# A change to a kernel

A Trainium2 kernel in raw Bass. Each change is traced through the code before it is run; then its result is given, and at the end why.

## The inputs

From the reference program:

~~~python
kernel_name = 'mk_gnn_resnorm_d1_gnn_r8_ec00a8'
~~~

The reference program's inputs, by name, type and shape:

~~~text
x: float32 [6250, 128]
src: int32 [200000]
dst: int32 [200000]
edge_attr_128: float32 [200000, 128]
L0_gnn_Wq: float32 [8, 128, 16]
L0_gnn_Wk: float32 [8, 128, 16]
L0_gnn_Wv: float32 [8, 128, 16]
L0_gnn_Wke: float32 [8, 128, 16]
L0_gnn_Wve: float32 [8, 128, 16]
L0_gnn_gq: float32 [8, 16]
L0_gnn_bq: float32 [8, 16]
L0_gnn_gk: float32 [8, 16]
L0_gnn_bk: float32 [8, 16]
L0_gnn_gv: float32 [8, 16]
L0_gnn_bv: float32 [8, 16]
L0_gnn_gke: float32 [8, 16]
L0_gnn_bke: float32 [8, 16]
L0_gnn_gve: float32 [8, 16]
L0_gnn_bve: float32 [8, 16]
L0_gnn_relk_W: float32 [32, 16]
L0_gnn_relk_b: float32 [16]
L0_gnn_relk_g: float32 [16]
L0_gnn_relk_beta: float32 [16]
L0_gnn_relv_W: float32 [32, 16]
L0_gnn_relv_b: float32 [16]
L0_gnn_relv_g: float32 [16]
L0_gnn_relv_beta: float32 [16]
L0_gnn_z_W: float32 [16, 16]
L0_gnn_z_b: float32 [16]
L0_gnn_z_g: float32 [16]
L0_gnn_z_beta: float32 [16]
~~~

## The kernel

This version passes the check below. Parts that the changes do not touch are left out, as marked.

~~~python
import numpy as np
import concourse.bass as bass
from concourse import mybir
from contextlib import ExitStack
P = 128
N, E, F, H, D = 6250, 200000, 128, 8, 16
C = D - 1
HC = H * C
TILES = 4
GE = TILES * P
GROUPS = -(-E // GE)
KT = -(-E // (P * P))
# ... lines 13 to 16 left out
BLOCKS = -(-N // P)
# ... lines 18 to 20 left out
AW = 2 * F
# ... lines 22 to 31 left out
BATCH = 3
# ... lines 33 to 36 left out
FB = 4
ONES = 0x3F803F80
UNROLL = 12
PEEL = 24
STORE_LAG = 12
def edge_attention(nc, a, out):
    f32, bf16, i32, u32 = mybir.dt.float32, mybir.dt.bfloat16, mybir.dt.int32, mybir.dt.uint32
    ctx = ExitStack()
    with ctx:
        def sb(name, shape, dt=f32):
            return ctx.enter_context(nc.sbuf_tensor(name, shape, dt))
# ... lines 48 to 60 left out
        banks = ctx.enter_context(nc.psum_tensor("banks", [P, 8, 512], f32))
        bank = [banks[:, i, :] for i in range(8)]
        ident = sb("ident", [P, P])
        eps_c = sb("eps_c", [P, 1])
# ... lines 65 to 91 left out
        sems = edges(nc, a, dict(sems=sems, table=table, q_rank=q_rank, sums_d=sums_d, qk_d=qk_d, feat_d=feat_d, banks=banks, ident=ident,
                          w_edge=w_edge, cols=cols, rank_i=rank_i, nfeat=nfeat, feat=feat, eps_c=eps_c))
        mid.close()
        tail(nc, a, dict(sems=sems, qk_d=qk_d, fresh_d=fresh_d, lse_d=lse_d, sums_d=sums_d, chain_d=chain_d, banks=banks, bank=bank, ident=ident,
# ... lines 96 to 100 left out
    def sb(self, name, shape, dt=mybir.dt.float32):
        return self.scope.enter_context(self.nc.sbuf_tensor(name, shape, dt))
# ... lines 103 to 109 left out
def start(nc, a, t):
    f32, bf16, i32, u32 = mybir.dt.float32, mybir.dt.bfloat16, mybir.dt.int32, mybir.dt.uint32
    ALU, ACT, AX = mybir.AluOpType, mybir.ActivationFunctionType, mybir.AxisListType
    banks, bank, ident, table = t["banks"], t["bank"], t["ident"], t["table"]
    ph = Phase(nc)
    sb, sem = ph.sb, ph.sem
# ... lines 116 to 278 left out
    with nc.allow_non_contiguous_dma(reason="small weight and index layouts"), nc.Block(no_gpsimd_drain=True) as block:
        @block.sync
        def _(sp):
# ... lines 282 to 290 left out
            sp.dma_start(flat(src_i[0:LOW]), parts(a["src"], 0, LOW)).then_inc(s_src, 16)
            sp.wait_ge(s_lead, 2)
            sp.dma_start(flat(src_i[LOW:KF_P]), parts(a["src"], LOW, KF_P)).then_inc(s_src, 16)
            sp.dma_start(flat(src_i[KF_P:KF_P + 1])[:, 0:rest], a["src"][whole:E].rearrange("(o e) -> o e", o=1)).then_inc(s_src, 16)
# ... lines 295 to 313 left out
            for c in range(NP + 3):
# ... lines 315 to 342 left out
                if c == ZEROS_AT:
                    sp.wait_ge(s_pool2, MASKS + 4)
                    sp.dma_start(t["q_rank"][N:N + P, :], zero_q[:]).then_inc(s_st, 16)
                    sp.dma_start(t["sums_d"][ZERO_ROW:SUM_ROWS, :].rearrange("(k p) c -> p k c", p=P), zero_s[:].unsqueeze(1).to_broadcast([P, 1 + KT, AW])).then_inc(s_st, 16)
# ... lines 347 to 358 left out
        def _(pool):
# ... lines 360 to 367 left out
            g.memset(ident[:], 0.0).then_inc(s_pool, 1)
# ... lines 369 to 383 left out
            g.memset(t["eps_c"][:], EPS).then_inc(s_pool, 1)
# ... lines 385 to 442 left out
        def _(dve):
# ... lines 444 to 465 left out
            v.tensor_tensor(out=w_c[:].rearrange("p i (h d) -> p (i h) d", d=D),
                            in0=w_all[:].rearrange("p i (h d) -> p (i h) d", d=D),
                            in1=w_mean[:].unsqueeze(2).to_broadcast([P, 5 * H, D]), op=ALU.subtract).then_inc(s_wc, 1)
# ... lines 469 to 550 left out
            v.tensor_tensor(out=zbd[:], in0=mask[:], in1=small[:, 4:4 + D].unsqueeze(1).to_broadcast([P, H, D]), op=ALU.mult).then_inc(s_mat, 1)
# ... lines 552 to 560 left out
            v.tensor_copy(out=t["beta_row"][:].rearrange("o (h d) -> o h d", d=D), in_=t["rows16"][0:1, 2, :].unsqueeze(1).to_broadcast([1, H, D])).then_inc(s_nrow, 1)
            v.tensor_copy(out=t["zb_row"][:].rearrange("o (h d) -> o h d", d=D), in_=t["rows16"][0:1, 0, :].unsqueeze(1).to_broadcast([1, H, D])).then_inc(s_nrow, 1)
            def count(k):
# ... lines 564 to 568 left out
                link(v.tensor_tensor(out=cmp4[:, 0:nb, :], in0=hits[:, bs, 0:P], in1=n_f[:, bs].unsqueeze(2).to_broadcast([P, nb, P]), op=ALU.is_lt))
                link(v.tensor_copy(out=w_of[:, bs], in_=hits[:, bs, P]))
                v.tensor_reduce(out=cnt[:, bs], in_=cmp4[:, 0:nb, :], axis=AX.X, op=ALU.add).then_inc(s_cnt, 1)
# ... lines 572 to 621 left out
            for c in range(NP + 6):
# ... lines 623 to 638 left out
                if pair(n):
                    b, nb, rows = pair(n)
                    dve.wait_ge(s_qs, n + 1)
                    v.tensor_tensor(out=q[0:rows, n % 3, 0:nb, :], in0=q[0:rows, n % 3, 0:nb, :],
                                    in1=t["q_bias"][0:rows].unsqueeze(1).to_broadcast([rows, nb, F]), op=ALU.add).then_inc(s_q, 1)
                    dve.wait_ge(s_u, n + 1)
                    v.tensor_tensor(out=tb[0:rows, n % 3, 0:nb, :], in0=tb[0:rows, n % 3, 0:nb, :],
                                    in1=t["table_bias"][0:rows].unsqueeze(1).to_broadcast([rows, nb, 2 * HC]), op=ALU.add).then_inc(s_tb, 1)
                n = c - 2
                if pair(n):
# ... lines 649 to 653 left out
                    v.tensor_tensor(out=tb[0:rows, n % 3, 0:nb, :].rearrange("p b (h c) -> p b h c", c=C),
                                    in0=second[n % 2][0:rows, 0:nb * 2 * HC].rearrange("p (b h c) -> p b h c", b=nb, c=C),
                                    in1=rstd[0:rows, n % 2, 0:nb, H:3 * H].unsqueeze(3).to_broadcast([rows, nb, 2 * H, C]), op=ALU.mult).then_inc(s_u, 1)
# ... lines 657 to 659 left out
                    v.tensor_tensor(out=q[0:rows, n % 3, 0:nb, :].rearrange("p b (h d) -> p b h d", d=D),
                                    in0=first[n % 2][0:rows, 0:nb, 3 * HC:3 * HC + F].rearrange("p b (h d) -> p b h d", d=D),
                                    in1=rstd[0:rows, n % 2, 0:nb, 0:H].unsqueeze(3).to_broadcast([rows, nb, H, D]), op=ALU.mult).then_inc(s_qs, 1)
                n = c - 1
                if pair(n):
# ... lines 665 to 668 left out
                    v.tensor_reduce(out=var[0:rows, 0:nb, :], in_=sq[0:rows, 0:nb, :].rearrange("p b (h c) -> p b h c", c=C),
                                    axis=AX.X, op=ALU.add).then_inc(s_var, 1)
# ... lines 671 to 684 left out
        def _(act):
# ... lines 686 to 702 left out
            sc_.activation(dst_x[:, :, 0:P], dst_i[:], ACT.Copy).then_inc(s_dstx, 1)
            act.wait_ge(s_src, 16 * 3)
            sc_.activation(src_f, src_i[:], ACT.Copy).then_inc(s_srcf, 1)
            act.wait_ge(s_wt, 1)
            sc_.activation(w_ct[:, 0:4, :].rearrange("p i n -> p (i n)"), bank[0], ACT.Copy).then_inc(s_wtc, 1)
            sc_.activation(w_ct[:, 4, :], bank[1][:, 0:F], ACT.Copy).then_inc(s_wtc, 1)
            act.wait_ge(s_rank, 1)
            sc_.activation(feat[:, 0, :, :], rank[:], ACT.Copy).then_inc(s_f0, 1)
            act.wait_ge(s_srct, 1)
            by_part = t["cols"][:].rearrange("e (p k) -> e k p", k=KT)
            for i in range(4):
                n = min(4, KT - 4 * i)
                sc_.activation(by_part[:, 4 * i:4 * i + n, :], src_ps[i].rearrange("e (k p) -> e k p", p=P), ACT.Copy).then_inc(s_srcc, 1)
            act.wait_ge(s_prod, 1)
            sc_.activation(t["ends_f"][:], e16_ps, ACT.Copy).then_inc(s_wev, 1)
            by_head = lambda ap: ap.rearrange("p (h k c) -> p h k c", h=H, k=2)
            halves = lambda ap: ap.rearrange("p (k h c) -> p h k c", h=H, k=2)
            sc_.activation(t["w_node"][:, 0:HC], bank[5][:, 0:HC], ACT.Copy).then_inc(s_wev, 1)
            sc_.activation(by_head(t["w_node"][:, HC:3 * HC]), halves(bank[5][:, HC:3 * HC]), ACT.Copy).then_inc(s_wev, 1)
            sc_.activation(t["w_node"][:, 3 * HC:3 * HC + F], bank[5][:, 3 * HC:3 * HC + F], ACT.Copy).then_inc(s_wev, 1)
            sc_.activation(by_head(t["w_node"][:, 3 * HC + F:NW]), halves(bank[6][:, 0:2 * HC]), ACT.Copy).then_inc(s_wev, 1)
            sc_.activation(by_head(t["table_bias"][:]), halves(bank[6][:, 2 * HC:4 * HC]), ACT.Copy).then_inc(s_wev, 1)
            sc_.activation(t["q_bias"][:], bank[2][:, P:2 * P], ACT.Copy).then_inc(s_wev, 1)
            sc_.activation(t["zfold"][:], bank[2][:, 2 * P:3 * P], ACT.Copy).then_inc(s_wev, 1)
            sc_.activation(by_head(t["w_edge"][:, 0:2 * HC]), halves(bank[7][:, 0:2 * HC]), ACT.Copy).then_inc(s_wev, 1)
            sc_.activation(by_head(t["w_edge"][:, 2 * HC:4 * HC]), halves(bank[7][:, 2 * HC:4 * HC]), ACT.Copy).then_inc(s_wev, 1)
            for c in range(NP + 5):
                n = c - 2
                if pair(n):
# ... lines 732 to 735 left out
                    sc_.activation(lnv[0:rows, 0:nb, :], var[0:rows, 0:nb, :], ACT.Ln, bias=t["eps_c"][0:rows, 0:1], scale=1.0 / D).then_inc(s_ln, 1)
# ... lines 737 to 740 left out
                    sc_.activation(rstd[0:rows, n % 2, 0:nb, :], lnv[0:rows, 0:nb, :], ACT.Exp, scale=-0.5).then_inc(s_r, 1)
# ... lines 742 to 749 left out
                if pair(n):
# ... lines 751 to 754 left out
                    sc_.activation(xt[:, n % 2, 0:nb, 0:rows], x_ps[:, 0:nb * F].rearrange("p (c n) -> p c n", c=nb)[:, :, 0:rows], ACT.Copy).then_inc(s_xc, 1)
                n = c - 4
                if pair(n):
                    b, nb, rows = pair(n)
                    act.wait_ge(s_r1, n + 1)
                    sc_.activation(qp[0:rows, b:b + nb, F:2 * F], q1[0:rows, n % 2, 0:nb, :], ACT.Copy).then_inc(s_2, 1)
                n = c - 3
                if pair(n):
# ... lines 763 to 766 left out
                    sc_.activation(qp[0:rows, b:b + nb, 0:F], q[0:rows, n % 3, 0:nb, :], ACT.Copy).then_inc(s_1, 1)
                if c == FEAT_AT:
                    act.wait_ge(s_sqr, 1)
                    sc_.activation(feat[:, 1, :, :], sq_rank, ACT.Copy).then_inc(s_f1, 1)
        @block.tensor
        def _(pe):
# ... lines 773 to 781 left out
            for i in range(5):
                at = bank[0][:, i * F:(i + 1) * F] if i < 4 else bank[1][:, 0:F]
                last = nc.tensor.transpose(at, w_c[:, i, :], ident[:])
            last.then_inc(s_wt, 1)
            pe.wait_ge(s_srcf, 1)
            for k in range(KT):
                if k == KT - 1:
                    pe.wait_ge(s_wtc, 2)
                last = nc.tensor.transpose(src_ps[k // 4][:, (k % 4) * P:(k % 4 + 1) * P], src_f[:, k, :], ident[:])
# ... lines 791 to 800 left out
            nc.tensor.transpose(locT_ps[:, 0:P], loc[:, 0, KT - 1:KT], ident[:])
            nc.tensor.transpose(locT_ps[:, P:2 * P], loc[:, 1, KT - 1:KT], ident[:]).then_inc(s_locT, 1)
            pe.wait_ge(s_relt, 1)
            pe.wait_ge(s_sm, 16 * SMALLS)
            nc.tensor.transpose(col_ps, col_in[:], ident[0:10, 0:10]).then_inc(s_colT, 1)
# ... lines 806 to 837 left out
            for c in range(NP + 1):
# ... lines 839 to 851 left out
                if pair(n):
# ... lines 853 to 856 left out
                    for c2 in range(nb):
                        last = nc.tensor.transpose(x_ps[:, c2 * F:c2 * F + rows], xb[0:rows, n % XR, c2, :], ident[0:rows, 0:rows])
# ... lines 859 to 862 left out
                    nc.tensor.matmul(lbn_ps, identx[:, 2:P + 2], lb[:, 0:BLOCKS], start=True, stop=False)
                    nc.tensor.matmul(lbn_ps, corner[:], lb[0:1, 1:BLOCKS + 1], start=False, stop=True).then_inc(s_lbn, 1)
                    pe.wait_ge(s_here, 1)
                    nc.tensor.matmul(pre_ps[:, 0:BLOCKS], tri[:], here[:], start=True, stop=True)
                    nc.tensor.matmul(pre_ps[:, BLOCKS:2 * BLOCKS], ones[:], here[:], start=True, stop=True).then_inc(s_pre, 1)
    ph.close([])
    return ph.sems
def edges(nc, a, t):
    f32, bf16, i32, u32 = mybir.dt.float32, mybir.dt.bfloat16, mybir.dt.int32, mybir.dt.uint32
    ALU, ACT, AX = mybir.AluOpType, mybir.ActivationFunctionType, mybir.AxisListType
# ... lines 873 to 879 stand in the diff
    feat = t["feat"]
    gcol = sb("e_gcol", [P, FB, BATCH * TILES], i32)
    ysq = sb("e_ysq", [P, 2, TILES, 2 * HC])
    yvar = sb("e_yvar", [P, 2, TILES, 2 * H])
    yln = sb("e_yln", [P, TILES, 2 * H])
    yr = sb("e_yr", [P, 2, TILES, 2 * H])
# ... lines 886 to 895 stand in the diff
    oh = sb("e_oh", [P, OR, TILES, P])
    agg = sb("e_agg", [P, AG, TILES, AW])
    qkt = sb("e_qkt", [P, 2, P])
    y_ps, u_ps = banks[:, 0:2, 0:4 * HC], banks[:, 2:4, 0:4 * HC]
    eat_ps, qx_ps, agg_ps, misc = banks[:, 4, :], banks[:, 5, :], banks[:, 6, :], banks[:, 7, :]
    s_ea = [sem(f"ea_loaded{i}") for i in range(EA)]
    s_ft = [sem(f"features_cols_loaded{i}") for i in range(FB)]
    s_q = [sem(f"q_loaded{i}") for i in range(QR)]
    s_ga = [sem(f"gathered{i}") for i in range(RR)]
    s_sst = [sem(f"sums_stored{i}") for i in range(AG)]
    s_qst = [sem(f"qk_stored{i}") for i in range(2)]
    s_tr, s_eat = sem("ea_transposed"), sem("eat_copied")
    s_y, s_ysq, s_yv, s_yl, s_yr = sem("y_projected"), sem("y_squared"), sem("y_summed"), sem("y_ln"), sem("y_rstd")
    s_u, s_p, s_pt, s_psq = sem("u_projected"), sem("p_scaled"), sem("rows_added"), sem("p_squared")
    s_ohtp, s_oht, s_ohp, s_oh = sem("oht_coded"), sem("oht_ready"), sem("oh_coded"), sem("oh_ready")
    s_qx, s_pq, s_z, s_zl, s_zr = sem("q_expanded"), sem("pq_ready"), sem("z_summed"), sem("z_ln"), sem("z_rstd")
    s_qk0, s_qk, s_w2, s_h, s_zw = sem("qk_dot"), sem("qk_ready"), sem("w2_ready"), sem("h_ready"), sem("z_weight")
    s_agg, s_ags = sem("summed_to_ranks"), sem("sums_copied")
    s_qkt, s_qktc, s_init = sem("qk_transposed"), sem("qkt_copied"), sem("edges_init")
    INIT = 2
    def every(eng, body, last):
        for c in range(PEEL):
            body(c, 0, False)
        turns = (GROUPS - 1 - PEEL) // UNROLL
        with eng.Fori(0, turns) as i:
            for u in range(UNROLL):
                body(PEEL + u, i, True)
        for c in range(PEEL + UNROLL * turns, last):
            body(c, 0, False)
    def use(x, i, ring):
        return (UNROLL // ring) * i + (x // ring + 1)
    def batch(x, i):
        return (UNROLL // BATCH) * i + x // BATCH
    def is_group(x, loop):
        return loop or 0 <= x < GROUPS
    nc.clear_and_free_semaphores(t["sems"])
    def is_batch_end(x, loop):
        return is_group(x, loop) and (x % BATCH == BATCH - 1 or (not loop and x == GROUPS - 1))
    def groups_in(x, loop):
        return BATCH if loop or x % BATCH == BATCH - 1 else x % BATCH + 1
    with nc.Block(no_gpsimd_drain=True) as block:
        @block.sync
        def _(sp):
            r_used = sp.alloc_register("sp_used")
            r_w = [sp.alloc_register(f"sp_first_rank{j}") for j in range(TILES)]
            def body(c, i, loop):
                if is_group(c, loop):
                    n, k = UNROLL * i + c, c % EA
                    if loop or c >= EA:
                        sp.wait_ge(s_tr, n - EA + 1)
                    if loop or c < GROUPS - 1:
# ... lines 947 to 953 left out
                    if c % BATCH == 0:
                        b, kb = batch(c, i), (c // BATCH) % FB
                        if loop or c >= BATCH * FB:
                            used = c - BATCH * (FB - 1)
                            if loop:
                                sp.reg_alu(r_used, n, BATCH * (FB - 1), ALU.subtract)
# ... lines 960 to 962 left out
                        sp.dma_start(feat[0:3, kb, :], t["feat_d"][:, bass.ds(BE * b, BE)]).then_inc(s_ft[kb], 16)
                        sp.dma_start(gcol[:, kb, :], t["cols"][:, bass.ds(BATCH * TILES * b, BATCH * TILES)]).then_inc(s_ft[kb], 16)
                x = c - 1
                if is_group(x, loop):
                    n, k = UNROLL * i + x, x % QR
                    sp.reg_load(r_w, t["rank_i"][0:1, bass.ds(TILES * n, TILES)])
                    first = [sp.snap(r_w[j], min_val=0, max_val=N) for j in range(TILES)]
                    if loop or x >= QR:
                        sp.wait_ge(s_qx, n - QR + 1)
# ... lines 972 to 974 left out
                if is_group(x, loop):
                    n, k = UNROLL * i + x, x % AG
# ... lines 977 to 979 left out
                if is_batch_end(x, loop):
                    b, kb, ng = batch(x, i), (x // BATCH) % 2, groups_in(x, loop)
                    sp.wait_ge(s_qktc, b + 1)
                    sp.dma_start(t["qk_d"][:, bass.ds(BE * b, GE * ng)].rearrange("h (t e) -> t h e", e=P), qkt[0:H * TILES * ng, kb, :]).then_inc(s_qst[kb], 16)
            every(sp, body, GROUPS + STORE_LAG)
            for k in range(AG):
                sp.wait_ge(s_sst[k], 16 * len(range(k, GROUPS, AG)))
            for k in range(2):
                sp.wait_ge(s_qst[k], 16 * len(range(k, BATCHES, 2)))
        @block.tensor
        def _(pe):
            def sums(x, i, loop, half):
                if is_group(x, loop):
                    n = UNROLL * i + x
                    if half == 0:
                        pe.wait_ge(s_h, n + 1)
                        pe.wait_ge(s_qk, n + 1)
                        pe.wait_ge(s_oh, n + 1)
                    if half or loop or x >= 1:
                        pe.wait_ge(s_ags, 2 * n + half)
                    for j in (2 * half, 2 * half + 1):
                        last = nc.tensor.matmul(agg_ps[:, (j % 2) * AW:(j % 2 + 1) * AW], oh[:, x % OR, j, :],
                                                hh[:, x % HR, j, :, :, :].rearrange("p h s d -> p (h s d)"), start=True, stop=True)
                    last.then_inc(s_agg, 1)
            def project(x, i, at, out_ps, s_out):
                for j in range(TILES):
                    last = nc.tensor.matmul(out_ps[:, j // 2, (j % 2) * 2 * HC:(j % 2 + 1) * 2 * HC], eat[:, x % 4, j * P:(j + 1) * P],
                                            t["w_edge"][:, at:at + 2 * HC], start=True, stop=True)
                last.then_inc(s_out, 1)
            def body(c, i, loop):
                x = c - 4
                if is_group(x, loop):
                    n, kb = UNROLL * i + x, (x // BATCH) % FB
                    pe.wait_ge(s_ft[kb], 32 * (i + (x // BATCH) // FB + 1))
                    if loop or x >= 2:
# ... lines 1015 to 1032 stand in the diff
                    pe.wait_ge(s_eat, n + 1)
# ... lines 1034 to 1045 stand in the diff
                    last.then_inc(s_ohp, 1)
                    pe.wait_ge(s_q[k], 64 * use(x, i, QR))
                    if loop or x >= 1:
                        pe.wait_ge(s_pq, n)
                    for j in range(TILES):
                        for part in range(3):
# ... lines 1052 to 1075 stand in the diff
                if is_group(x, loop):
                    n, k = UNROLL * i + x, x % AG
                    act.wait_ge(s_agg, 2 * n + half + 1)
                    if half == 0 and (loop or x >= AG):
                        act.wait_ge(s_sst[k], 16 * (use(x, i, AG) - 1))
                    nc.scalar.activation(agg[:, k, 2 * half:2 * half + 2, :].rearrange("p j c -> p (j c)"), agg_ps, ACT.Copy).then_inc(s_ags, 1)
            def body(c, i, loop):
                x = c - 4
                if is_group(x, loop):
                    n = UNROLL * i + x
                    act.wait_ge(s_ohtp, n + 1)
                    if loop or x >= 2:
                        act.wait_ge(s_qx, n - 1)
                    nc.scalar.activation(oht[:, x % 2, :], misc, ACT.Relu).then_inc(s_oht, 1)
                if is_group(c, loop):
                    n = UNROLL * i + c
                    act.wait_ge(s_tr, n + 1)
# ... lines 1093 to 1099 stand in the diff
                    act.wait_ge(s_pt, n + 1)
                    if loop or x >= ZR:
                        act.wait_ge(s_z, n - ZR + 1)
                    nc.scalar.activation(z[:, x % ZR, :, 0:2 * H, 0:C], p[:, k, :, :, :, 0:C].rearrange("p t h k c -> p t (h k) c"), ACT.Square).then_inc(s_psq, 1)
                x = c - 1
                if is_group(x, loop):
                    n = UNROLL * i + x
                    act.wait_ge(s_y, n + 1)
                    if loop or x >= 2:
                        act.wait_ge(s_yv, n - 1)
                    nc.scalar.activation(ysq[:, x % 2, :, :].rearrange("p (b t) c -> p b (t c)", b=2), y_ps, ACT.Square).then_inc(s_ysq, 1)
                x = c - 3
                if is_group(x, loop):
                    n = UNROLL * i + x
                    act.wait_ge(s_yv, n + 1)
                    if loop or x >= 1:
                        act.wait_ge(s_yr, n)
                    nc.scalar.activation(yln[:], yvar[:, x % 2, :, :], ACT.Ln, bias=t["eps_c"][:, 0:1], scale=1.0 / D).then_inc(s_yl, 1)
                x = c - 5
                if is_group(x, loop):
                    n = UNROLL * i + x
                    act.wait_ge(s_ohp, n + 1)
# ... lines 1122 to 1127 stand in the diff
                    act.wait_ge(s_yl, n + 1)
                    if loop or x >= 2:
                        act.wait_ge(s_p, n - 1)
                    nc.scalar.activation(yr[:, x % 2, :, :], yln[:], ACT.Exp, scale=-0.5).then_inc(s_yr, 1)
                x = c - 7
                if is_group(x, loop):
                    n = UNROLL * i + x
# ... lines 1135 to 1159 stand in the diff
            last_node = pool.alloc_register("last_node")
            nodes_less_2 = pool.to_reg(N - 2)
            def body(c, i, loop):
                x = c - 3
                if is_group(x, loop):
                    n, k, kb = UNROLL * i + x, x % RR, (x // BATCH) % FB
                    pool.wait_ge(s_ft[kb], 32 * (i + (x // BATCH) // FB + 1))
                    if loop or x >= RR:
                        pool.wait_ge(s_pt, n - RR + 1)
                    pool.reg_add(last_node, nodes_less_2, 1)
                    for j in range(TILES):
                        at = (x % BATCH) * TILES + j
                        g.indirect_dma_start(out=rows[:, k, j, :], out_offset=None, in_=table,
                                             in_offset=bass.IndirectOffsetOnAxis(ap=gcol[:, kb, at:at + 1].bitcast(u32), axis=0),
                                             bounds_check=last_node, oob_is_err=True).then_inc(s_ga[k], 16)
            every(pool, body, GROUPS + 3)
        @block.vector
        def _(dve):
            v = nc.vector
            v.memset(p[:, :, :, :, :, C:D], 1.0).then_inc(s_init, 1)
            v.memset(hh[:, :, :, :, 0, C:D], 1.0).then_inc(s_init, 1)
            dve.wait_ge(s_init, INIT)
            def body(c, i, loop):
                x = c - 5
                if is_group(x, loop):
                    n, k = UNROLL * i + x, x % PR
                    dve.wait_ge(s_ga[x % RR], 64 * use(x, i, RR))
# ... lines 1187 to 1199 stand in the diff
                    dve.wait_ge(s_pt, n + 1)
                    dve.wait_ge(s_qx, n + 1)
                    if loop or x >= ZR:
                        dve.wait_ge(s_z, n - ZR + 1)
# ... lines 1204 to 1210 stand in the diff
                    if loop or x >= HR:
                        dve.wait_ge(s_agg, 2 * (n - HR) + 2)
                        dve.wait_ge(s_qkt, batch(x - HR, i) + 1)
                    v.tensor_tensor(out=hh[:, x % HR, :, :, 1, C], in0=qk0[:], in1=z[:, x % ZR, :, 2 * H:3 * H, C], op=ALU.add).then_inc(s_qk, 1)
                x = c - 6
                if is_group(x, loop):
# ... lines 1217 to 1234 stand in the diff
                    dve.wait_ge(s_yr, n + 1)
                    dve.wait_ge(s_u, n + 1)
                    if loop or x >= PR:
                        dve.wait_ge(s_h, n - PR + 1)
                        dve.wait_ge(s_psq, n - PR + 1)
                    v.tensor_tensor(out=p[:, k, :, :, :, 0:C].rearrange("p (b t) h k c -> p b (t h k) c", b=2),
# ... lines 1241 to 1253 stand in the diff
                    n = UNROLL * i + x
                    dve.wait_ge(s_ysq, n + 1)
# ... lines 1256 to 1262 stand in the diff
    f32, bf16, i32, u32 = mybir.dt.float32, mybir.dt.bfloat16, mybir.dt.int32, mybir.dt.uint32
    ALU, ACT, AX = mybir.AluOpType, mybir.ActivationFunctionType, mybir.AxisListType
    ident, rows16, banks, bank = t["ident"], t["rows16"], t["banks"], t["bank"]
    ZG, ZBETA = 1, 2
    NSUB = 14
    SUB = CE // NSUB
    TIL = SUB // P
    HALF_E = SUB // 2
    RS, LR = 4, 2
    PARTS = [(0, 1), (1, 4), (4, 9), (9, NSUB)]
    UNITS, HALF = 2 * KT, KT * P
# ... lines 1274 to 1280 left out
    sb, sem = ph.sb, ph.sem
# ... lines 1282 to 1287 left out
    sums = sb("t_sums", [P, BLOCKS, AW])
    flat = sums[:].rearrange("p b c -> p (b c)")
# ... lines 1290 to 1328 left out
    zr, zn, yc, agt = ring(2), ring(2), ring(2), ring(2)
# ... lines 1330 to 1364 left out
        both = pair.rearrange("p k (b s f) -> p k b s f", b=2, s=2)[:, :, :, part, :]
# ... lines 1366 to 1370 left out
    with nc.allow_non_contiguous_dma(reason="rows of 512 bytes"), nc.Block(no_gpsimd_drain=True) as block:
        @block.gpsimd
        def _(pool):
# ... lines 1374 to 1385 left out
            def add_beta(n):
                if turn(n):
                    nb, rows = turn(n)
                    pool.wait_ge(s_xl[n % XBR], 16 * (n // XBR + 1))
                    g.tensor_tensor(out=xb[n % XBR][0:rows, 0:nb, :], in0=xb[n % XBR][0:rows, 0:nb, :],
                                    in1=beta_b[0:rows, :].unsqueeze(1).to_broadcast([rows, nb, F]), op=ALU.add).then_inc(s["xb"], 1)
            for k in range(KT):
                pool.wait_ge(s_cbc, k // 2 + 1)
                g.indirect_dma_start(out=t["sums_d"], out_offset=bass.IndirectOffsetOnAxis(ap=t["carry_idx"][:, k:k + 1].bitcast(u32), axis=0),
# ... lines 1395 to 1397 left out
            def gather_sums(n):
                if turn(n):
                    for b in range(NBK * n, NBK * n + turn(n)[0]):
                        g.indirect_dma_start(out=sums[:, b, :], out_offset=None, in_=t["sums_d"],
                                             in_offset=bass.IndirectOffsetOnAxis(ap=t["sum_idx"][:, b:b + 1].bitcast(u32), axis=0),
# ... lines 1403 to 1414 left out
            for n in range(TURNS):
# ... lines 1416 to 1418 left out
                for b in range(nb):
                    g.indirect_dma_start(out=lg[n % 3][:, b, :], out_offset=None, in_=t["lse_d"],
                                         in_offset=bass.IndirectOffsetOnAxis(ap=idx[:, NBK * n + b:NBK * n + b + 1].bitcast(u32), axis=0),
# ... lines 1422 to 1458 left out
        def _(dve):
# ... lines 1460 to 1471 left out
            link(v.tensor_tensor(out=ge, in0=t["end_pos"][:].unsqueeze(2).to_broadcast([P, BLOCKS, CHUNKS + 1]),
                                 in1=thr[:].unsqueeze(1).to_broadcast([P, BLOCKS, CHUNKS + 1]), op=ALU.is_ge))
            link(v.tensor_tensor(out=oc[:], in0=ge[:, :, 0:CHUNKS], in1=ge[:, :, 1:CHUNKS + 1], op=ALU.subtract))
            link(v.tensor_reduce(out=nc_[:], in_=ge[:, :, 1:CHUNKS + 1], axis=AX.X, op=ALU.add))
            link(v.scalar_tensor_tensor(out=nc_[:], in0=nc_[:], scalar=-float(CE), in1=t["end_pos"][:], op0=ALU.mult, op1=ALU.add))
            link(v.tensor_copy(out=idx[:], in_=nc_[:]))
            link(v.tensor_tensor(out=ge[:, :, 0:CHUNKS], in0=t["first_pos"][:, 0:BLOCKS].unsqueeze(2).to_broadcast([P, BLOCKS, CHUNKS]),
                                 in1=thr[:, 0:CHUNKS].unsqueeze(1).to_broadcast([P, BLOCKS, CHUNKS]), op=ALU.is_lt))
            link(v.tensor_tensor(out=ocx[:, 0:BLOCKS, 1:CHUNKS], in0=oc[:, :, 1:CHUNKS], in1=ge[:, :, 1:CHUNKS], op=ALU.mult))
            link(v.tensor_reduce(out=nc_[:], in_=ocx[:, 0:BLOCKS, 1:CHUNKS], axis=AX.X, op=ALU.add))
            link(v.tensor_scalar(out=ocx[:, 0:BLOCKS, 0], in0=nc_[:], scalar1=-1.0, scalar2=1.0, op0=ALU.mult, op1=ALU.add))
            v.tensor_scalar(out=nident[:], in0=ident[:], scalar1=-1.0, scalar2=None, op0=ALU.mult).then_inc(s_oc, 1)
# ... lines 1484 to 1490 left out
            link(v.scalar_tensor_tensor(out=cen[:, 0, :, :], in0=same_b[:, :, 0:1].to_broadcast([P, H, D]), scalar=-1.0 / D,
                                        in1=ident[:].rearrange("p (h d) -> p h d", d=D), op0=ALU.mult, op1=ALU.add))
            v.tensor_tensor(out=cen[:, 1, :, :], in0=cen[:, 0, :, :], in1=rows16[:, ZG, :].unsqueeze(1).to_broadcast([P, H, D]), op=ALU.mult).then_inc(s_cen, 1)
# ... lines 1494 to 1554 left out
            v.tensor_tensor(out=b_col[:], in0=same_b[:, :, 0], in1=bank[7][:, 3 * P:3 * P + 1].to_broadcast([P, H]), op=ALU.mult).then_inc(s_bc, 1)
            dve.wait_ge(s_rep, 1)
            v.tensor_tensor(out=bdl[:], in0=same_b[:], in1=bank[7][:, 3 * P + H:3 * P + 2 * H].unsqueeze(1).to_broadcast([P, CB, H]), op=ALU.mult).then_inc(s_bdl, 1)
# ... lines 1558 to 1562 left out
            for c in range(TURNS + 6):
# ... lines 1564 to 1573 left out
                if turn(n):
# ... lines 1575 to 1579 left out
                    v.tensor_tensor(out=hc(lt[rr, 0:nb, :]), in0=hc(lg[n % 3][rr, 0:nb, :]),
                                    in1=oc[rr, bs, :].unsqueeze(2).to_broadcast([rows, nb, H, CHUNKS]), op=ALU.mult).then_inc(s["lt"], 1)
                n = c - 3
                if turn(n):
# ... lines 1584 to 1588 left out
                    v.tensor_reduce(out=var[rr, 0:nb, :], in_=hd(zq[rr, 0:nb, :]), axis=AX.X, op=ALU.add).then_inc(s["var"], 1)
# ... lines 1590 to 1599 left out
                if turn(n):
# ... lines 1601 to 1605 left out
                    v.tensor_reduce(out=la[n % 2][rr, 0:nb, :], in_=hc(lt[rr, 0:nb, :]), axis=AX.X, op=ALU.add).then_inc(s["la"], 1)
                n = c - 4
                if turn(n):
# ... lines 1609 to 1615 left out
                    v.tensor_tensor(out=out_.rearrange("p (k b) (h d) -> p k (b h) d", k=2, d=D) if whole else hd(out_)[:, 0, :, :],
                                    in0=centred(n, rr, nb, 1).rearrange("p k b (h d) -> p k b h d", d=D) if whole else centred(n, rr, nb, 1).rearrange("p b (h d) -> p (b h) d", d=D),
                                    in1=(r_.rearrange("p (k b) h -> p k (b h)", k=2).unsqueeze(3).to_broadcast([rows, 2, 2 * H, D]) if whole
                                         else r_[:, 0, :].unsqueeze(2).to_broadcast([rows, H, D])), op=ALU.mult).then_inc(s["zn"], 1)
                n = c - 1
                if turn(n):
# ... lines 1622 to 1627 left out
                    v.tensor_tensor(out=hd(a1[rr, 0:nb, :]), in0=hs(sums[rr, bs, :])[:, :, :, 0, :],
                                    in1=lse[rr, 0:nb, :].unsqueeze(3).to_broadcast([rows, nb, H, D]), op=ALU.mult).then_inc(s["a1"], 1)
# ... lines 1630 to 1648 left out
                if turn(n):
# ... lines 1650 to 1654 left out
                    v.tensor_tensor(out=hd(ag[rr, 0:nb, :]), in0=hs(sums[rr, bs, :])[:, :, :, 1, :], in1=hd(a1[rr, 0:nb, :]), op=ALU.subtract).then_inc(s["ag"], 1)
                n = c - 4
                if turn(n):
# ... lines 1658 to 1660 left out
                    v.tensor_reduce(out=m1[rr, 0:nb], in_=y[rr, 0:nb, :], axis=AX.X, op=ALU.add).then_inc(s["m1"], 1)
                n = c - 5
                if turn(n):
# ... lines 1664 to 1668 left out
                    v.tensor_reduce(out=v1[rr, 0:nb], in_=yq[rr, 0:nb, :], axis=AX.X, op=ALU.add).then_inc(s["v1"], 1)
# ... lines 1670 to 1680 left out
        def _(act):
            flags = t["fresh_d"].rearrange("(c e) -> c e", e=CE)
            for k, (a0, a1_) in enumerate(PARTS):
                act.dma_start(fresh[:, a0 * SUB:a1_ * SUB], flags[:, a0 * SUB:a1_ * SUB].unsqueeze(0).to_broadcast([H, CHUNKS, (a1_ - a0) * SUB])).then_inc(s_x[k], 16)
# ... lines 1685 to 1693 left out
            sc_.activation(zb_col[:], bank[7][:, 0:1], ACT.Copy).then_inc(s_biasc, 1)
            sc_.activation(beta_b[:], bank[7][:, P:2 * P], ACT.Copy).then_inc(s_biasc, 1)
            act.wait_ge(s_oct, 1)
            sc_.activation(ocxt[:, 0:4, :].rearrange("p g n -> p (g n)"), bank[4][:, 0:4 * P], ACT.Copy).then_inc(s_occ, 1)
            sc_.activation(ocxt[:, 4:GROUPS_C, :].rearrange("p g n -> p (g n)"), bank[5][:, 0:(GROUPS_C - 4) * P], ACT.Copy).then_inc(s_occ, 1)
            def ln_of(k):
                act.wait_ge(s_s, k + 1)
                sc_.activation(ratio[:, k % RS, :], x[:, k * SUB:(k + 1) * SUB], ACT.Ln).then_inc(s_ln, 1)
            def copy_lse(k):
# ... lines 1703 to 1707 left out
                sc_.activation(lse_sb[:, k % LR, 0:4, :].rearrange("p t c -> p (t c)"), bank[4][:, 0:4 * P], ACT.Copy).then_inc(s_lc, 1)
                sc_.activation(lse_sb[:, k % LR, 4:TIL, :].rearrange("p t c -> p (t c)"), bank[5][:, 0:(TIL - 4) * P], ACT.Copy).then_inc(s_lc, 1)
            for k in range(NSUB):
                lo, hi = k * SUB, (k + 1) * SUB
                if k == 2:
                    for kk in range(SETS):
                        n = min(4, UNITS - 4 * kk)
                        act.wait_ge(s_ct, kk + 1)
                        sc_.activation(xt_t[:, 4 * kk * P:(4 * kk + n) * P], bank[6 + kk % 2][:, 0:n * P], ACT.Copy).then_inc(s_cc, 1)
                if k == 5:
                    for kk in range(SETS):
                        n = min(4, UNITS - 4 * kk) // 2
                        act.wait_ge(s_cb, kk + 1)
                        sc_.activation(back[:, 2 * kk:2 * kk + n, :].rearrange("p k c -> p (k c)"), bank[6 + kk % 2][:, 0:n * AW], ACT.Copy).then_inc(s_cbc, 1)
                act.wait_ge(s_e, k + 1)
                sc_.activation(x[:, lo:hi].rearrange("p (b e) -> p b e", b=2), banks[:, 2 * (k % 2):2 * (k % 2) + 2, 0:HALF_E], ACT.Exp).then_inc(s_xe, 1)
                act.wait_ge(s_d, k + 1)
                sc_.activation(ratio[:, k % RS, :], ratio[:, k % RS, :], ACT.Exp).then_inc(s_xd, 1)
# ... lines 1726 to 1730 left out
            sc_.activation(ab, ab, ACT.Exp).then_inc(s_abx, 1)
# ... lines 1732 to 1736 left out
            sc_.activation(ln_s, sc, ACT.Ln).then_inc(s_lns, 1)
            copy_lse(NSUB - 1)
            for c in range(TURNS + 6):
                n = c - 4
                if turn(n):
# ... lines 1742 to 1746 left out
                    sc_.activation(lnv[rr, 0:nb, :], var[rr, 0:nb, :], ACT.Ln, bias=t["eps_c"][rr, 0:1], scale=1.0 / D).then_inc(s["lnv"], 1)
                n = c - 4
                if turn(n):
# ... lines 1750 to 1754 left out
                    sc_.activation(r[n % 2][rr, 0:nb, :], lnv[rr, 0:nb, :], ACT.Exp, scale=-0.5).then_inc(s["r"], 1)
                n = c - 6
                if turn(n):
# ... lines 1758 to 1762 left out
                    sc_.activation(l1[rr, 0:nb], v1[rr, 0:nb], ACT.Ln, bias=t["eps_c"][rr, 0:1], scale=1.0 / F).then_inc(s["l1"], 1)
# ... lines 1764 to 1766 left out
                    sc_.activation(r1[n % 2][rr, 0:nb], l1[rr, 0:nb], ACT.Exp, scale=-0.5).then_inc(s["r1"], 1)
# ... lines 1768 to 1786 left out
                if turn(n):
# ... lines 1788 to 1792 left out
                    sc_.activation(zr[n % 2][:, 0:nb, rr], bank[1 + n % 2][:, 0:nb * rows].rearrange("p (b n) -> p b n", n=rows),
                                   ACT.Relu, bias=zb_col[:, 0:1], scale=1.0).then_inc(s["relu"], 1)
                n = c
                if turn(n):
# ... lines 1797 to 1801 left out
                    sc_.activation(lex[rr, 0:nb, :], lab[rr, 0:nb, :], ACT.Exp, scale=-1.0).then_inc(s["lex"], 1)
                n = c
                if turn(n):
# ... lines 1805 to 1809 left out
                    sc_.activation(lln[rr, 0:nb, :], lex[rr, 0:nb, :], ACT.Ln, bias=t["one_c"][rr, 0:1], scale=1.0).then_inc(s["lln"], 1)
                n = c - 1
                if turn(n):
# ... lines 1813 to 1817 left out
                    sc_.activation(agt[n % 2][:, 0:nb, rr], bank[0][:, 0:nb * P].rearrange("p (b n) -> p b n", n=P)[:, :, rr], ACT.Copy).then_inc(s["agt"], 1)
# ... lines 1819 to 1836 left out
        def _(pe):
# ... lines 1838 to 1855 left out
            for k in range(NSUB):
# ... lines 1857 to 1878 left out
                if k == 4:
                    pe.wait_ge(s_cs, 2)
                    pe.wait_ge(s_cc, SETS)
                    for kk in range(SETS):
                        if kk >= 2:
                            pe.wait_ge(s_cbc, kk - 1)
                        for j in range(min(4, UNITS - 4 * kk)):
                            tile, half = divmod(4 * kk + j, 2)
                            src = half * HALF + tile * P
# ... lines 1888 to 1892 left out
            nc.tensor.transpose(bank[7][0:1, P:2 * P], ends[:, 1:2], ident[:]).then_inc(s_tp, 1)
# ... lines 1894 to 1897 left out
            nc.tensor.transpose(bank[7][0:1, 2 * P:3 * P], ends[:, 2:3], ident[:]).then_inc(s_tp, 1)
# ... lines 1899 to 1957 left out
~~~

## The check

Each version is built for the chip and then run in the instruction-level simulator with its race detector on. The run must end, and the outputs must be finite and agree with the reference within bounds. A version can fail by a data race, a semaphore race, a deadlock, NaN or inf, wrong values, a read of memory that it has not written, or a refusal by the build. The simulator fills memory that was never written with NaN and refuses most reads of bytes that still belong to an earlier tile. The race detector takes semaphore waits and drains, with what follows from them, as order. Queue order serves between TensorE's matmuls and transposes, except in the row-tile case below; on another engine it does not order a compute instruction's write after an earlier compute instruction's read, whatever the distance. It also counts as data races, when nothing orders them, two engines on one PSUM bank and 32-partition quadrant, reads included; two matmuls from different row tiles of one tiling mode into one bank and quadrant; and two Pool instructions in which different Q7 cores both read or both write the same 16 partitions, the cores being counted from each operand's start partition. A wait on an engine's compute instruction covers its earlier compute instructions. Most reads of SBUF or PSUM bytes last written under another tensor's name are refused, padding included.

## Change 1, to the kernel above

~~~diff
--- before.py
+++ after.py
@@ -873,7 +873,7 @@
     table, banks, ident = t["table"], t["banks"], t["ident"]
     ph = Phase(nc)
     sb, sem = ph.sb, ph.sem
-    EA, QR, RR, PR, HR, OR, AG, ZR = 4, 6, 3, 6, 6, 6, 4, 3
+    EA, QR, RR, PR, HR, OR, AG, ZR, WR = 4, 6, 3, 6, 6, 6, 4, 4, 4
     ea = sb("e_ea", [P, EA, TILES, F])
     eat = sb("e_eat", [P, 4, GE])
     qw = sb("e_q", [P, QR, TILES, 3 * F], bf16)
@@ -886,10 +886,10 @@
     rows = sb("e_rows", [P, RR, TILES, 2 * HC])
     p = sb("e_p", [P, PR, TILES, H, 2, D])
     z = sb("e_z", [P, ZR, TILES, 3 * H, D])
-    zs = sb("e_zs", [P, 2, TILES, 3 * H])
+    zs = sb("e_zs", [P, WR, TILES, 3 * H])
     zln = sb("e_zln", [P, TILES, 2 * H])
-    zr = sb("e_zr", [P, 2, TILES, H])
-    zw = sb("e_zw", [P, 2, TILES, H, 2])
+    zr = sb("e_zr", [P, WR, TILES, H])
+    zw = sb("e_zw", [P, WR, TILES, H, 2])
     qk0 = sb("e_qk0", [P, TILES, H])
     hh = sb("e_h", [P, HR, TILES, H, 2, D])
     oht = sb("e_oht", [P, 2, GE], bf16)
@@ -1015,18 +1015,18 @@
                         pe.wait_ge(s_oh, n - 1)
                     elif x == 1:
                         pe.wait_ge(s_oht, 1)
-                    if loop or x >= 6 + BATCH - 1:
-                        pe.wait_ge(s_qktc, batch(x - 6 - (BATCH - 1), i) + 1)
                     nc.tensor.matmul(misc, t["nfeat"][:], feat[:, kb, (x % BATCH) * GE:(x % BATCH + 1) * GE], start=True, stop=True).then_inc(s_ohtp, 1)
                 if is_group(c, loop):
                     n, k = UNROLL * i + c, c % EA
                     pe.wait_ge(s_ea[k], 16 * use(c, i, EA) if loop or c < GROUPS - 1 else 16 * use(c, i, EA) + 16)
                     if loop or c >= 1:
                         pe.wait_ge(s_eat, n)
+                    if loop or c >= 11 + BATCH - 1:
+                        pe.wait_ge(s_qktc, batch(c - 11 - (BATCH - 1), i) + 1)
                     for j in range(TILES):
                         last = nc.tensor.transpose(eat_ps[:, j * P:(j + 1) * P], ea[:, k, j, :], ident[:])
                     last.then_inc(s_tr, 1)
-                sums(c - 9, i, loop, 0)
+                sums(c - 10, i, loop, 0)
                 x = c - 1
                 if is_group(x, loop):
                     n = UNROLL * i + x
@@ -1034,12 +1034,22 @@
                     if loop or x >= 1:
                         pe.wait_ge(s_ysq, n)
                     project(x, i, 0, y_ps, s_y)
+                x = c - 10
+                if is_batch_end(x, loop):
+                    n, ng = UNROLL * i + x, groups_in(x, loop)
+                    x0 = x - (ng - 1)
+                    pe.wait_ge(s_qk, n + 1)
+                    if not loop and c >= GROUPS:
+                        pe.wait_ge(s_eat, GROUPS)
+                    if loop or x >= BATCH:
+                        pe.wait_ge(s_qktc, batch(x, i))
+                    h0 = x0 % HR
+                    src = hh[:, h0:h0 + ng, :, :, 1, C].rearrange("p g t h -> p (g t h)")
+                    nc.tensor.transpose(eat_ps[0:H * TILES * ng, 0:P], src, ident[:]).then_inc(s_qkt, 1)
                 x = c - 5
                 if is_group(x, loop):
                     n, k, kb = UNROLL * i + x, x % QR, (x // BATCH) % FB
                     pe.wait_ge(s_oht, n + 2 if loop or x < GROUPS - 1 else n + 1)
-                    if not loop and x == GROUPS - 1:
-                        pe.wait_ge(s_qktc, (x - 5 - (BATCH - 1)) // BATCH + 1)
                     for j in range(TILES):
                         at = (x % BATCH) * GE + j * P
                         last = nc.tensor.matmul(misc[:, j * P:(j + 1) * P], feat[:, kb, at:at + P], t["nfeat"][:], start=True, stop=True)
@@ -1052,24 +1062,14 @@
                             last = nc.tensor.matmul(qx_ps[:, j * F:(j + 1) * F], oht[:, x % 2, j * P:(j + 1) * P],
                                                     qw[:, k, j, part * F:(part + 1) * F], start=(part == 0), stop=(part == 2))
                     last.then_inc(s_qx, 1)
-                sums(c - 9, i, loop, 1)
+                sums(c - 10, i, loop, 1)
                 x = c - 3
                 if is_group(x, loop):
                     n = UNROLL * i + x
                     if loop or x >= 1:
                         pe.wait_ge(s_p, n)
                     project(x, i, 2 * HC, u_ps, s_u)
-                x = c - 9
-                if is_batch_end(x, loop):
-                    n, ng = UNROLL * i + x, groups_in(x, loop)
-                    x0 = x - (ng - 1)
-                    pe.wait_ge(s_oh, n + 5 if loop or x + 5 <= GROUPS else GROUPS)
-                    if loop or x >= BATCH:
-                        pe.wait_ge(s_qktc, batch(x, i))
-                    h0 = x0 % HR
-                    src = hh[:, h0:h0 + ng, :, :, 1, C].rearrange("p g t h -> p (g t h)")
-                    nc.tensor.transpose(misc[0:H * TILES * ng, 0:P], src, ident[:]).then_inc(s_qkt, 1)
-            every(pe, body, GROUPS + 9)
+            every(pe, body, GROUPS + 10)
         @block.scalar
         def _(act):
             def copy_sums(x, i, loop, half):
@@ -1093,7 +1093,7 @@
                     if loop or c >= 4:
                         act.wait_ge(s_u, n - 3)
                     nc.scalar.activation(eat[:, c % 4, :], eat_ps, ACT.Copy).then_inc(s_eat, 1)
-                copy_sums(c - 9, i, loop, 0)
+                copy_sums(c - 10, i, loop, 0)
                 x = c - 5
                 if is_group(x, loop):
                     n, k = UNROLL * i + x, x % PR
@@ -1122,6 +1122,13 @@
                     if loop or x >= OR:
                         act.wait_ge(s_agg, 2 * (n - OR) + 2)
                     nc.scalar.activation(oh[:, x % OR, :, :].rearrange("p j n -> p (j n)"), misc, ACT.Relu).then_inc(s_oh, 1)
+                x = c - 10
+                if is_batch_end(x, loop):
+                    b, kb, ng = batch(x, i), (x // BATCH) % 2, groups_in(x, loop)
+                    act.wait_ge(s_qkt, b + 1)
+                    if loop or x // BATCH >= 2:
+                        act.wait_ge(s_qst[kb], 16 * (2 * i + (x // BATCH) // 2))
+                    nc.scalar.activation(qkt[0:H * TILES * ng, kb, :], eat_ps[0:H * TILES * ng, 0:P], ACT.Copy).then_inc(s_qktc, 1)
                 x = c - 3
                 if is_group(x, loop):
                     n = UNROLL * i + x
@@ -1135,25 +1142,18 @@
                     act.wait_ge(s_z, n + 1)
                     if loop or x >= 1:
                         act.wait_ge(s_zw, n)
-                    nc.scalar.activation(zln[:], zs[:, x % 2, :, 0:2 * H], ACT.Ln, bias=t["eps_c"][:, 0:1], scale=1.0 / D).then_inc(s_zl, 1)
-                copy_sums(c - 9, i, loop, 1)
+                    nc.scalar.activation(zln[:], zs[:, x % WR, :, 0:2 * H], ACT.Ln, bias=t["eps_c"][:, 0:1], scale=1.0 / D).then_inc(s_zl, 1)
+                copy_sums(c - 10, i, loop, 1)
                 x = c - 7
                 if is_group(x, loop):
                     n = UNROLL * i + x
                     act.wait_ge(s_zl, n + 1)
-                    if loop or x >= 2:
-                        act.wait_ge(s_qk0, n - 1)
-                        act.wait_ge(s_h, n - 1)
-                    nc.scalar.activation(zr[:, x % 2, :, :], zln[:, :, 0:2 * H:2], ACT.Exp, scale=-0.5).then_inc(s_zr, 1)
-                    nc.scalar.activation(zw[:, x % 2, :, :, 0], zln[:, :, 1:2 * H:2], ACT.Exp, scale=-0.5).then_inc(s_zw, 1)
-                x = c - 9
-                if is_batch_end(x, loop):
-                    b, kb, ng = batch(x, i), (x // BATCH) % 2, groups_in(x, loop)
-                    act.wait_ge(s_qkt, b + 1)
-                    if loop or x // BATCH >= 2:
-                        act.wait_ge(s_qst[kb], 16 * (2 * i + (x // BATCH) // 2))
-                    nc.scalar.activation(qkt[0:H * TILES * ng, kb, :], misc[0:H * TILES * ng, 0:P], ACT.Copy).then_inc(s_qktc, 1)
-            every(act, body, GROUPS + 9)
+                    if loop or x >= WR:
+                        act.wait_ge(s_qk0, n - WR + 1)
+                        act.wait_ge(s_h, n - WR + 1)
+                    nc.scalar.activation(zr[:, x % WR, :, :], zln[:, :, 0:2 * H:2], ACT.Exp, scale=-0.5).then_inc(s_zr, 1)
+                    nc.scalar.activation(zw[:, x % WR, :, :, 0], zln[:, :, 1:2 * H:2], ACT.Exp, scale=-0.5).then_inc(s_zw, 1)
+            every(act, body, GROUPS + 10)
         @block.gpsimd
         def _(pool):
             g = nc.gpsimd
@@ -1187,13 +1187,13 @@
                     dve.wait_ge(s_p, n + 1)
                     v.tensor_tensor(out=p[:, k, :, :, :, 0:C].rearrange("p t h k c -> p (t h k) c"), in0=p[:, k, :, :, :, 0:C].rearrange("p t h k c -> p (t h k) c"),
                                     in1=rows[:, x % RR, :, :].rearrange("p t (h c) -> p (t h) c", c=C), op=ALU.add).then_inc(s_pt, 1)
-                x = c - 8
+                x = c - 9
                 if is_group(x, loop):
                     n = UNROLL * i + x
                     dve.wait_ge(s_zr, n + 1)
                     if loop or x >= 1:
                         dve.wait_ge(s_qk, n)
-                    v.tensor_tensor(out=qk0[:], in0=zs[:, x % 2, :, 2 * H:3 * H], in1=zr[:, x % 2, :, 0:H], op=ALU.mult).then_inc(s_qk0, 1)
+                    v.tensor_tensor(out=qk0[:], in0=zs[:, x % WR, :, 2 * H:3 * H], in1=zr[:, x % WR, :, 0:H], op=ALU.mult).then_inc(s_qk0, 1)
                 x = c - 6
                 if is_group(x, loop):
                     n, k = UNROLL * i + x, x % PR
@@ -1204,7 +1204,7 @@
                         dve.wait_ge(s_qk, n - ZR + 1)
                     v.tensor_tensor(out=z[:, x % ZR, :, 2 * H:3 * H, :], in0=p[:, k, :, :, 0, :],
                                     in1=qx_ps.rearrange("p (t h d) -> p t h d", t=TILES, d=D), op=ALU.mult).then_inc(s_pq, 1)
-                x = c - 8
+                x = c - 9
                 if is_group(x, loop):
                     n = UNROLL * i + x
                     dve.wait_ge(s_qk0, n + 1)
@@ -1217,18 +1217,18 @@
                     n = UNROLL * i + x
                     dve.wait_ge(s_psq, n + 1)
                     dve.wait_ge(s_pq, n + 1)
-                    if loop or x >= 2:
-                        dve.wait_ge(s_zl, n - 1)
-                        dve.wait_ge(s_qk0, n - 1)
-                    v.tensor_reduce(out=zs[:, x % 2, :, :], in_=z[:, x % ZR, :, :, 0:C], axis=AX.X, op=ALU.add).then_inc(s_z, 1)
-                x = c - 8
+                    if loop or x >= WR:
+                        dve.wait_ge(s_zl, n - WR + 1)
+                        dve.wait_ge(s_qk0, n - WR + 1)
+                    v.tensor_reduce(out=zs[:, x % WR, :, :], in_=z[:, x % ZR, :, :, 0:C], axis=AX.X, op=ALU.add).then_inc(s_z, 1)
+                x = c - 9
                 if is_group(x, loop):
                     n = UNROLL * i + x
                     dve.wait_ge(s_qk, n + 1)
                     dve.wait_ge(s_zw, n + 1)
-                    if loop or x >= 2:
-                        dve.wait_ge(s_h, n - 1)
-                    v.tensor_tensor(out=zw[:, x % 2, :, :, 1], in0=hh[:, x % HR, :, :, 1, C], in1=zw[:, x % 2, :, :, 0], op=ALU.mult).then_inc(s_w2, 1)
+                    if loop or x >= WR:
+                        dve.wait_ge(s_h, n - WR + 1)
+                    v.tensor_tensor(out=zw[:, x % WR, :, :, 1], in0=hh[:, x % HR, :, :, 1, C], in1=zw[:, x % WR, :, :, 0], op=ALU.mult).then_inc(s_w2, 1)
                 x = c - 4
                 if is_group(x, loop):
                     n, k = UNROLL * i + x, x % PR
@@ -1241,13 +1241,13 @@
                                     in0=u_ps.rearrange("p b (h c) -> p b h c", c=C),
                                     in1=yr[:, x % 2, :, :].rearrange("p (b t) h -> p b (t h)", b=2).unsqueeze(3).to_broadcast([P, 2, 4 * H, C]),
                                     op=ALU.mult).then_inc(s_p, 1)
-                x = c - 8
+                x = c - 9
                 if is_group(x, loop):
                     n, k = UNROLL * i + x, x % PR
                     dve.wait_ge(s_w2, n + 1)
                     v.tensor_tensor(out=hh[:, x % HR, :, :, :, 0:C].rearrange("p t h s c -> p (t h) s c"),
                                     in0=p[:, k, :, :, 1, 0:C].rearrange("p t h c -> p (t h) c").unsqueeze(2).to_broadcast([P, TILES * H, 2, C]),
-                                    in1=zw[:, x % 2, :, :, :].rearrange("p t h s -> p (t h) s").unsqueeze(3).to_broadcast([P, TILES * H, 2, C]),
+                                    in1=zw[:, x % WR, :, :, :].rearrange("p t h s -> p (t h) s").unsqueeze(3).to_broadcast([P, TILES * H, 2, C]),
                                     op=ALU.mult).then_inc(s_h, 1)
                 x = c - 2
                 if is_group(x, loop):
@@ -1256,7 +1256,7 @@
                     if loop or x >= 2:
                         dve.wait_ge(s_yl, n - 1)
                     v.tensor_reduce(out=yvar[:, x % 2, :, :], in_=ysq[:, x % 2, :, :].rearrange("p t (h c) -> p t h c", c=C), axis=AX.X, op=ALU.add).then_inc(s_yv, 1)
-            every(dve, body, GROUPS + 8)
+            every(dve, body, GROUPS + 9)
     ph.close([])
     return ph.sems
 def tail(nc, a, t, out):
~~~

### Trace

1. The diff, hunk by hunk.
- ZR goes from 3 to 4 and WR=4 is new.
- `zs`, `zr` and `zw` go from 2 slots to WR slots; `z` grows through ZR.
- PE: the `s_qktc` wait before the `misc` coding matmul goes; a new `s_qktc` wait stands before the `ea` transposes into `eat_ps` (bank 4). `sums` moves from c-9 to c-10.
- PE: the qk transpose moves from `misc` (bank 7) at c-9, end of body, to `eat_ps` at c-10, after `project(c-1)`. Its `s_oh` wait is replaced by an `s_qk` wait and, only when `not loop and c >= GROUPS`, an `s_eat` wait. The last-group `s_qktc` wait before the `oh` coding goes.
- ACT: `copy_sums` moves to c-10; the qkt copy moves to after the `oh` Relu and reads `eat_ps`; `zr`/`zw` waits use WR.
- DVE: the chain `qk0`, `qk`, `w2`, `h` moves from c-8 to c-9; slots follow WR.
- The `every` ends grow by one.

2. Loop geometry. GROUPS = ceil(200000/512) = 391. Turns = (390-24)//12 = 30, so the peel covers 0..23, the loop 24..383 and the tail 384 on. Rings 4, 6 and 3 all divide 12. The lowest x of the moved work in the loop is 24-10 = 14, so `x % WR` and `batch(x, i)` stay consistent across turns. PE and ACT end at c=400, covering x=390 at c-10; DVE ends at c=399, covering x=390 at c-9. No group is lost.

3. Is `z` reuse ordered with four slots? `z` pq at c-6 overwrites group c-10. It waits `s_z >= n-3` and `s_qk >= n-3`, meaning group n-4 is finished. That group's `qk` came at DVE body c-1. ACT's Square at c-5 overwrites group c-9 in columns 0:2H and waits `s_z, n - ZR + 1`, which covers the reduce that reads them. Both close.

4. Do the small rings hold? `zs` for group n waits `s_zl >= n-3` and `s_qk0 >= n-3`: group n-4 has been read. `qk0` of group n-4 with n=c-6 is c-10, done one body earlier. ACT's `zr` and `zw` for n wait `s_qk0` and `s_h` of n-4. `zw[...,1]` on DVE waits `s_h` of n-4. No slot is overwritten early and no wait points forward.

5. Does the later chain stall another ring? `p` at c-4 waits `s_h >= n-5`, i.e. group c-10, which DVE did in body c-1. `oh` at c-5 with OR=6 waits `s_agg` of group c-11, given by PE in body c-1. `qk` at c-9 waits `s_agg` of c-15 and the qk transpose of its batch, whose end is at most c-13 and so transposed by body c-3. No cycle here.

6. With the last `s_qktc` wait gone, is `misc` safe at c=395, where `oh` coding of 390 follows ACT's Relu of 389? PE's `sums(385, ..., 0)` stands earlier in that body and waits `s_ags >= 770`, which is `copy_sums(384, half 1)` in ACT body 394. In ACT order that follows the Relu of 389, and a wait on an engine's compute instruction covers its earlier compute instructions. Bank 7 is therefore ordered, and the transpose no longer uses it.

7. Now bank 4. Its users are: PE `ea` transposes of group c (`s_tr` to c+1), ACT copy to `eat` (`s_eat` to c+1), PE qk transpose, ACT copy to `qkt` (`s_qktc`). First batch end is x=2, at c=12. PE body 12 in order:
- coding matmul of group 8, waiting `s_oh >= 7`;
- `pe.wait_ge(s_eat, n)` with n=12, so groups 0..11 are copied;
- four transposes of group 12 fill `eat_ps`, `s_tr` = 13;
- `sums(2, half 0)`: `s_h >= 3`, `s_qk >= 3`, `s_oh >= 3`, `s_ags >= 4`;
- `project` with x=11: `pe.wait_ge(s_eat, n + 1)` is again `s_eat >= 12`, and `s_ysq >= 11`;
- qk transpose: `s_qk >= 3`; the `s_eat` wait is skipped since 12 < 391; `x >= BATCH` is false;
- write of `eat_ps[0:96, 0:128]`.

8. Does any of those waits imply `s_eat >= 13`, the copy of group 12? ACT does that copy in its body 12, after `act.wait_ge(s_tr, n + 1)`. `s_ags >= 4` is `copy_sums(1, half 1)` in ACT body 11. `s_ysq >= 11` is group 10's Square, ACT body 11. `s_oh >= 7` is group 6, ACT body 11. `s_qk` and `s_h` of group 2 are DVE body 11, and DVE's inputs for it come from ACT's work on old groups, none of which depends on `s_tr` = 13. The first later PE wait that reaches ACT body 12 is `s_oht`, for group 8, but it stands after the qk transpose and ACT does that Relu before the copy. So nothing orders ACT's read of `eat_ps` before PE's overwrite.

9. Is it only a bank conflict? It is both: the bytes on partitions 0..95, columns 0..127 are the same as those of the first tile of group 12, and quadrants 0 to 2 of bank 4 are shared by a TensorE write and a ScalarE read. The PSUM page of the Trainium skill states that such simultaneous access is not arbitrated and must be guarded by semaphore per bank and quadrant.

10. Middle trip: loop, u=0, i=0, c=24 gives x=14, 14%3=2, a batch end. `s_eat >= 24` is what is held; 25 would be needed. The added wait `s_qktc >= batch(x, i)` = 4 is ACT body 21. Same hole. Last: c=391 and above have `s_eat >= 391`, and there no new `ea` transposes exist, so those are closed. The open cases are every batch end with c from 12 to 390.

11. The other direction: `ea` transposes of c=13 after the qkt copy of batch 0 wait `s_qktc >= (13-13)//3 + 1` = 1, closed. At c=24: `batch(11, 0) + 1` = 4, the batch ended at x=11 and c=21. At c=25, `batch(12) + 1` = 5 is the batch with x=14, c=24. These close. ACT meets `s_qkt >= b+1` with PE's transpose already issuable, so no deadlock.

12. Operands: the transpose reads fp32 `hh` with 96 columns in SBUF and writes fp32 to PSUM at partition 0; with ng=1 for group 390, 32 rows. Legal. Growth is 6144 bytes for `z` and 1536 for the small rings; the full total cannot be formed from the printed lines.

13. Weighing. The build should take it and no wait is circular. The unordered pair of step 8 exists on every schedule, first at c=12, long before the output is compared. Damaged `eat` values might follow too, but the detector meets the pair first. The forecast is a data race on `eat_ps` in bank 4.

Verdict before the run: it fails with a data race (chance of passing: 5 in 100).

### Result

The version failed with a data race.

~~~text
PsumBankConflict: PSUM bank conflict (core 0): Activation READ(banks) and the earlier PE WRITE(banks) both use PSUM bank 4, partitions 0-31, and nothing orders them: the earlier instruction is PE instruction #519 and engine Activation is only synchronized with PE instructions through #512.
Prior Instruction I-4540 :  PE Matmult wait:S[qk_ready]>=3 out=[dt.float32@banks_set+2048:[[4096, 96], [1, 128]]] in=[dt.float32@ident_set:[[128, 128], [1, 128]], dt.float32@e_h_set+31:[[6144, 128], [32, 96]]] start_tensor_calc=True stop_tensor_calc=True is_transpose=True tile_size=(128, 128) tile_position=(0, 0)  update:S[qk_transposed]++1
Current Instruction I-6665 : ACT Activation wait:S[u_projected]>=9 out=[dt.float32@e_eat_set:[[2048, 128], [1, 512]]] in=[dt.float32@banks_set+2048:[[4096, 128], [1, 512]], 0, 1, 0] func=ActivationFunctionType.Copy  update:S[eat_copied]++1
~~~

## Trying a fix

Step 8 found this fault. I-4540 is batch 0's qk transpose (qk_ready>=3); I-6665, with u_projected>=9, is ACT's eat copy of group 12. The transpose must wait for the current body's copy, s_eat >= n + 11, capped at GROUPS once no new group is transposed.

~~~diff
--- before.py
+++ after.py
@@ -1040,6 +1040,5 @@
                     x0 = x - (ng - 1)
                     pe.wait_ge(s_qk, n + 1)
-                    if not loop and c >= GROUPS:
-                        pe.wait_ge(s_eat, GROUPS)
+                    pe.wait_ge(s_eat, n + 11 if loop or c < GROUPS else GROUPS)
                     if loop or x >= BATCH:
                         pe.wait_ge(s_qktc, batch(x, i))
~~~

With x = c - 10, n + 11 counts the copy of the current body's group in peel, loop and tail, so the overwrite follows the read. ACT reaches that copy using only s_ohtp, s_tr, s_u and earlier work, all issued before the transpose, so no cycle appears. The s_qktc wait guards the next group's transposes. No storage is added. The remaining risk is a race elsewhere in the moved chain or ring depths that the early stop hid. Chance of passing: 88 in 100.

The patched version passed the check.

The run confirms that the wait on `s_eat` orders the overwrite and that nothing else in the change fails the check, though the patched version was not run on a chip. The patch cures the fault with no more order than needed, since `n + 11` counts exactly the copy that still reads the bank. It gives up the unsafe overlap of that copy with the qk transpose at batch ends, and PE's later instructions of that body stand behind the same wait. The printed lines show no second place to mend.

## Why change 1 failed

Two engines on one PSUM bank and quadrant need a semaphore between them. The check counts this as a race, and the Trainium skill's PSUM page says that the chip raises an error and colliding reads mostly return wrong data. Before the change the transpose stood in `misc` behind an `s_oh` wait. A chip would be harmed, and late copies would take qk values for `ea` (not run).

The trace in hindsight. Steps 7 and 8 decided it, and both hold: they count what each PE wait reaches and find none that covers the newest copy. Step 10 gives the range that the repair had to cover, batch ends with c from 12 to 390. The failing run already settled that the version builds, so the space total left open in step 12 is no obstacle. The patched version changes only the `s_eat` wait, so its pass also bears out the closings in steps 3 to 6 and 11 under the check. The trace named no separate second fault, and none showed.

To carry over. When a change moves a PSUM write into a bank that another engine still drains, check in the first, middle and last trips that a wait before the write covers, directly or through what follows from it, that engine's newest read of the old data, and that no guard skips it where that read can still be pending.
